# A change to a kernel

A Trainium2 kernel in raw Bass. Each change is traced through the code before it is run; then its result is given, and at the end why.

## The inputs

From the reference program:

~~~python
kernel_name = 'mk_seq_preln_d1_jaxref_r8_a2981b'
_drawn_inputs = setup_inputs
def setup_inputs(seed: int=0):
    np.random.seed(seed)
    _w = jnp.asarray
    def _L0_attn_setup():
        import jax, jax.numpy as jnp
        import numpy as np
        D_K, D_MODEL, NUM_HEADS = (64, 128, 16)
        def _xavier(key, shape):
            fan_in, fan_out = (shape[-2], shape[-1])
            limit = float(np.sqrt(6.0 / (fan_in + fan_out)))
            return jax.random.uniform(key, shape, jnp.float32, -limit, limit)
        key = jax.random.key(seed)
        kx, kq, kk, kv, ko = jax.random.split(key, 5)
        x = jax.random.normal(kx, (2, 256, D_MODEL), dtype=jnp.float32)
        w_q = _xavier(kq, (NUM_HEADS, D_MODEL, D_K))
        w_k = _xavier(kk, (NUM_HEADS, D_MODEL, D_K))
        w_v = _xavier(kv, (NUM_HEADS, D_MODEL, D_K))
        w_o = _xavier(ko, (NUM_HEADS * D_K, D_MODEL))
        return {'x': x, 'w_q': w_q, 'w_k': w_k, 'w_v': w_v, 'w_o': w_o}
    _L0_attn_in = _L0_attn_setup()
    def _L0_ffn_setup():
        import math
        import jax, jax.numpy as jnp
        import numpy as np
        B, S, D, F, E = (8, 256, 128, 512, 8)
        CAPACITY_FACTOR = 1.0
        key = jax.random.key(seed)
        k1, k2, k3, k4 = jax.random.split(key, 4)
        x = jax.random.normal(k1, (B, S, D), dtype=jnp.float32)
        Wr = jax.random.normal(k2, (D, E), dtype=jnp.float32) * (1.0 / math.sqrt(D))
        W1 = jax.random.normal(k3, (E, D, F), dtype=jnp.float32) * (1.0 / math.sqrt(D))
        W2 = jax.random.normal(k4, (E, F, D), dtype=jnp.float32) * (1.0 / math.sqrt(F))
        return {'x': x, 'Wr': Wr, 'W1': W1, 'W2': W2}
    _L0_ffn_in = _L0_ffn_setup()
    _d = {'L0_attn_x': _L0_attn_in['x'], 'L0_attn_w_q': _L0_attn_in['w_q'], 'L0_attn_w_k': _L0_attn_in['w_k'], 'L0_attn_w_v': _L0_attn_in['w_v'], 'L0_attn_w_o': _L0_attn_in['w_o'], 'L0_ffn_Wr': _L0_ffn_in['Wr'], 'L0_ffn_W1': _L0_ffn_in['W1'], 'L0_ffn_W2': _L0_ffn_in['W2']}
    _x0 = _d['L0_attn_x']
    _d['L0_attn_x'] = jax.random.normal(jax.random.fold_in(jax.random.key(seed), 1), (4, 1024, 128), dtype=_x0.dtype)
    del _x0
    return _d
def setup_inputs(seed=0):
    import zlib
    import numpy as np
    out = dict(_drawn_inputs(seed))
    spreads = {}
    factors = {}
    for name, (base, spread) in spreads.items():
        noise = np.random.default_rng([zlib.crc32(name.encode()), seed]).standard_normal(out[name].shape)
        drawn = base * np.exp(spread * noise) if base else spread * noise
        out[name] = jnp.asarray(drawn.astype(out[name].dtype))
    for name, factor in factors.items():
        out[name] = (out[name] * factor).astype(out[name].dtype)
    return out
~~~

## The kernel

This version passes the check below. Parts that the changes do not touch are left out, as marked.

~~~python
from contextlib import ExitStack
import concourse.bass as bass
from concourse import mybir
F32 = mybir.dt.float32
F32R = mybir.dt.float32r
I32 = mybir.dt.int32
U32 = mybir.dt.uint32
BF16 = mybir.dt.bfloat16
ALU = mybir.AluOpType
ACT = mybir.ActivationFunctionType
AX_X = mybir.AxisListType.X
P = 128
HALF = 512
EPS = 1e-5
OCTS = 4
def block_kernel(nc, x_in, w_q, w_k, w_v, w_o, w_r, w_1, w_2, out):
    B, S, D = x_in.shape
    H, _, DK = w_q.shape
    E, _, F = w_1.shape
# ... lines 20 to 22 left out
    KT = S // P
    HT = HALF // P
# ... lines 25 to 29 left out
    ST = CAP // P
    SCALE = 1.0 / float(DK) ** 0.5
    KC = DK + 1
# ... lines 33 to 40 left out
    W = D + 2
    slots_d = nc.dram_tensor("tokens_by_slot", (E * CAP, W), F32, kind="Internal").ap()
    out_rows = out.rearrange("b s d -> (b s) d")
    with ExitStack() as ctx:
        def sb(name, shape, dt=F32):
            return ctx.enter_context(nc.sbuf_tensor(name, shape, dt))
        def sem(name):
            return ctx.enter_context(nc.semaphore(name))
        x2 = sb("x2", [P, TT * W])[:, :].rearrange("p (t w) -> p t w", w=W)
        ring = sb("ring", [P, KT * S])
# ... lines 51 to 68 left out
        with ExitStack() as later:
            def sb_later(name, shape, dt=F32):
                return later.enter_context(nc.sbuf_tensor(name, shape, dt))
# ... lines 72 to 78 left out
        keysA = [[sb(f"keysA{i}{p}", [P, S], F32R) for p in range(2)] for i in range(2)]
        queriesA = [[sb(f"queriesA{i}{p}", [P, S], F32R) for p in range(2)] for i in range(2)]
        keysB = [[sb(f"keysB{i}{p}", [KC, S], F32R) for p in range(2)] for i in range(2)]
        queriesB = [[sb(f"queriesB{i}{p}", [KC, S], F32R) for p in range(2)] for i in range(2)]
        hT = sb("hT", [P, T])
        h2T = hT[:, 0:S]
        wst = [sb(f"wst{i}", [P, 6 * DK]) for i in range(2)]
        wo = [sb(f"wo{i}", [P, D]) for i in range(3)]
        h_high, h_low = (sb(n, [P, S], F32R) for n in ("h_high", "h_low"))
        w_high, w_low = ([sb(f"{n}{i}", [P, 4 * DK], F32R) for i in range(2)] for n in ("w_high", "w_low"))
        qk_high, qk_rest = ([sb(f"{n}{i}", [P, HALF], F32R) for i in range(2)] for n in ("qk_high", "qk_rest"))
        V = [sb(f"V{i}", [P, KT * P]) for i in range(2)]
        acc = [sb(f"acc{i}", [P, S]) for i in range(2)]
# ... lines 92 to 94 left out
        mxw = [sb(f"mxw{i}", [P, 2 * HT]) for i in range(2)]
        mxt = [sb(f"mxt{i}", [2 * HT, P], F32R) for i in range(2)]
        ones = sb("ones", [P, DK])
        XE = min(E, KT * S // (ST * W))
        def xe(e):
            at = (e % XE) * ST * W
            return ring[:, at:at + ST * W].rearrange("p (n w) -> p n w", w=W)
        def P_tile(kt, p):
            at = (2 * kt + p) * HALF
            return ring[:, at:at + HALF]
        def P_both(kt):
            return ring[:, kt * S:(kt + 1) * S]
        ps_w = ctx.enter_context(nc.psum_tensor("ps_w", [P, 2 * S], F32))
# ... lines 108 to 119 stand in the diff
        first_placed = [sem(f"first_placed{g}") for g in range(2)]
        x_loaded = [sem(f"x_loaded{b}") for b in range(B)]
        w_loaded = [sem(f"w_loaded{i}") for i in range(2)]
        wo_loaded = [sem(f"wo_loaded{i}") for i in range(3)]
# ... lines 124 to 138 left out
        qk_done = sem("qk_done")
# ... lines 140 to 146 left out
        m_done = [sem(f"m_done{p}") for p in range(2)]
        maxed = sem("maxed")
        c_turned = sem("c_turned")
        c_copied = sem("c_copied")
# ... lines 151 to 207 left out
        def turn_bank(b, g):
            return ps_s[g] if b == 0 else lent_turn
        def sums_bank(j, h):
            return lent_qk if (j, h) == (LAST, 0) else ps_s[2]
        end_heads = [[[lent_max, lent_turn]] * 2, [[lent_max, lent_turn], ps_s[0:2]]]
        end_sums = [lent_qk, ps_z]
        end_turns = [lent_qk, lent_max]
        centre_bank = [ps_s[0], ps_s[1], ps_s[2], ps_z]
# ... lines 216 to 225 stand in the diff
        CLEAR_FROM, CLEARED = 3, 2 * P
        LAST = PAIRS - 1
        def joint(j):
            return j < LAST - 1
# ... lines 230 to 250 left out
        def part_of(u):
            b, t0, nt = ROUTED[u]
            return slice(b * QT + t0, b * QT + t0 + nt)
# ... lines 254 to 262 left out
        def _(sp):
# ... lines 264 to 268 left out
            def load_weights(j, par):
                hp = j % HP
                view = wst[par][:, 0:4 * DK].rearrange("p (h t k) -> p h t k", h=2, t=2)
                if j == 0:
                    view = wst[par][:, 0:4 * DK].rearrange("p (t h k) -> p h t k", h=2, t=2)
                sp.dma_start(view[:, :, 0, :], wq_d[:, 2 * hp:2 * hp + 2, :]).then_inc(w_loaded[par], 16)
                sp.dma_start(view[:, :, 1, :], wk_d[:, 2 * hp:2 * hp + 2, :]).then_inc(w_loaded[par], 16)
                sp.dma_start(wst[par][:, 4 * DK:6 * DK].rearrange("p (h k) -> p h k", h=2),
# ... lines 277 to 282 left out
            load_weights(1, 1)
            load_wo(0)
            load_wo(1)
            load_tokens(2)
# ... lines 287 to 311 stand in the diff
                sp.dma_start(queriesB[0][1][0:DK, c].bitcast(F32),
                             first_rest_q[DK:P, c].bitcast(F32)).then_inc(first_placed[1], 16)
            def place(j, par, use):
                half, p = divmod(use, 2)
                c = slice(half * HALF, (half + 1) * HALF)
                s = use % 2
                upper_rows, lower_rows = slice(0, DK), slice(DK, P)
                hi, lo = (upper_rows, lower_rows) if p == 0 else (lower_rows, upper_rows)
                q, k = qk_high[s][0:DK, :].bitcast(F32), qk_high[s][DK:P, :].bitcast(F32)
                sp.wait_ge(qk_cast, 4 * (j - 1) + use + 1)
                if use < 3:
                    sp.dma_start(keysA[par][p][hi, c].bitcast(F32), k).then_inc(high_placed[s], 16)
                sp.dma_start(queriesA[par][p][hi, c].bitcast(F32), q).then_inc(high_placed[s], 16)
                sp.dma_start(queriesA[par][p][lo, c].bitcast(F32), q).then_inc(high_placed[s], 16)
                sp.dma_start(keysB[par][p][0:DK, c].bitcast(F32), k).then_inc(high_placed[s], 16)
                sp.wait_ge(qk_low, 4 * (j - 1) + use + 1)
                sp.dma_start(keysA[par][p][lo, c].bitcast(F32),
                             qk_rest[s][DK:P, :].bitcast(F32)).then_inc(low_placed[s], 16)
                sp.dma_start(queriesB[par][p][0:DK, c].bitcast(F32),
                             qk_rest[s][0:DK, :].bitcast(F32)).then_inc(low_placed[s], 16)
            def place_max(j, par, h):
                sp.wait_ge(c_copied, 2 * j + h + 1)
                for p in range(2):
                    sp.dma_start(queriesB[par][p][DK:KC, h * HALF:(h + 1) * HALF].bitcast(F32)
                                 .rearrange("o (t q) -> o t q", q=P),
                                 mxt[h][p * HT:(p + 1) * HT, :].bitcast(F32)).then_inc(c_placed, 16)
            def spread_sums(j):
                sp.wait_ge(recip_done, 4 * sums_no(j, 1))
                for h in range(2):
                    if j > 0:
                        sp.wait_ge(z_ready, 2 * (j - 1) + h + 1)
                    for p in range(2):
                        made = sums[p * DK + h * DK // 2:p * DK + (h + 1) * DK // 2, :]
                        for k in range(2):
                            sp.dma_start(by_sums[h][p * DK + k * DK // 2:p * DK + (k + 1) * DK // 2, :], made
                                         ).then_inc(spread[h], 16)
            def pair(j, par, b):
# ... lines 349 to 357 stand in the diff
                    load_weights(j + 2, par)
                if not last:
                    if not known(j, 0):
                        sp.wait_ge(scores_ready, 2 * UNITS * j)
                    for use in range(2 if known(j, 0) else 0, 4):
                        place(j + 1, nxt, use)
                if known(j, 0):
                    load_tokens(3)
                place_max(j, par, 1)
# ... lines 367 to 371 left out
                if not last:
                    place_max(j + 1, nxt, 0)
# ... lines 374 to 400 left out
        def _(pool):
# ... lines 402 to 409 left out
            for n in range(4):
                if n > 0:
                    pool.wait_ge(keys_filled, n)
                pool.memset(keysB[n // 2][n % 2][DK:KC, :].bitcast(F32), -1.0).then_inc(keys_filled, 1)
# ... lines 414 to 430 left out
                then(pool.tensor_tensor(y, y, t, ALU.mult))
                then(pool.tensor_tensor(t, moments[:, n, :, 0], y, ALU.mult))
                pool.tensor_scalar(t, t, -1.0, 0.0, ALU.mult, ALU.add).then_inc(root_ready, 1)
# ... lines 434 to 446 stand in the diff
                          channel_multiplier=1).then_inc(row_numbers, 1)
            def scatter(u, tiles):
                b, t0, nt = ROUTED[u]
# ... lines 450 to 458 left out
            def split_low_weights(j, par):
                pool.wait_ge(w_high_split, j - 1)
                pool.tensor_tensor(w_low[par][:, :], wst[par][:, 0:4 * DK], w_high[par][:, :].bitcast(F32),
                                   ALU.subtract).then_inc(w_low_split, 1)
            def split_low_tokens(b, g):
                pool.wait_ge(high_split, 2 * b + g + 1)
                c, at = slice(g * HALF, (g + 1) * HALF), b * S + g * HALF
                pool.tensor_tensor(h_low[:, c], hT[:, at:at + HALF], h_high[:, c].bitcast(F32),
                                   ALU.subtract).then_inc(low_split, 1)
# ... lines 468 to 509 left out
        def _(act):
            def copy_hT(b, g):
                n = 2 * b + g
                act.wait_ge(h_turned, n + 1)
                act.activation(hT[:, n * HALF:(n + 1) * HALF], turn_bank(b, g),
                               ACT.Copy).then_inc(hT_ready, 1)
            for g in range(2):
                copy_hT(0, g)
            def copy_h2T(b, g):
# ... lines 519 to 521 left out
                act.activation(h2T[:, g * HALF:(g + 1) * HALF], lent_turn, ACT.Copy).then_inc(h2T_ready, 1)
# ... lines 523 to 526 left out
            def normalise(n, b, g, tile, done):
# ... lines 528 to 531 left out
                ins.then_inc(done, 1)
# ... lines 533 to 537 left out
            def end_copy(h, k):
                at = (2 * h + k) * 2 * P
                act.wait_ge(end_turned, 2 * h + k + 1)
                act.activation(h2T[:, at:at + 2 * P], end_turns[k][:, 0:2 * P], ACT.Copy).then_inc(end_copied, 1)
            def copy_wr():
                act.wait_ge(wr_made, 1)
                act.activation(wr_c[:, :], lent_turn[:, 0:E], ACT.Copy).then_inc(wr_ready, 1)
            def clear_slots(n):
                act.wait_ge(blank_ready, 2)
# ... lines 547 to 556 stand in the diff
                if not (known(j, 1) and use < 2):
                    act.wait_ge(high_placed[s], (112 if s else 128) * (j - 1) + 64 * (use // 2))
                    act.wait_ge(qk_low, 4 * (j - 1) + use - 1)
                act.wait_ge(qk_done, 4 * j + use + 1)
                if use == 3:
                    act.activation(keysA[par][1][DK:P, HALF:S], bank[DK:P, :], ACT.Copy).then_inc(key_direct, 1)
                act.activation(qk_high[s][:, :], bank, ACT.Copy).then_inc(qk_cast, 1)
            def split_high_weights(j, par):
                act.wait_ge(w_loaded[par], 48 * (j // 2) + 48)
                act.activation(w_high[par][:, :], wst[par][:, 0:4 * DK], ACT.Copy).then_inc(w_high_split, 1)
            def split_high_tokens(b, g):
                act.wait_ge(hT_ready, 2 * b + g + 1)
                if b > 0:
                    act.wait_ge(qk_done, 4 * HP * b - 2 + 2 * g)
                c, at = slice(g * HALF, (g + 1) * HALF), b * S + g * HALF
                act.activation(h_high[:, c], hT[:, at:at + HALF], ACT.Copy).then_inc(high_split, 1)
            def copy_v(j, par, half, bank):
                act.wait_ge(v_done, 2 * j + half + 1)
                act.activation(V[par][:, half * HALF:(half + 1) * HALF], bank,
                               ACT.Copy).then_inc(v_copied, 1)
            def copy_max(j, h, bank):
                act.wait_ge(c_turned, 2 * j + h + 1)
                act.activation(mxt[h][:, :], bank[0:2 * HT, 0:P], ACT.Copy).then_inc(c_copied, 1)
            def copy_z(j, h):
# ... lines 581 to 583 left out
                act.activation(z[j % 2][h][:, :], ps_z[:, :], ACT.Copy).then_inc(z_copied, 1)
            def copy_sums_out(j, h):
# ... lines 586 to 588 left out
                elif (j, h) in ((LAST - 1, 1), (LAST, 0)):
                    act.wait_ge(z_ready, 2 * j + h)
                elif j > 0:
                    for g in range(2):
                        act.wait_ge(spread[g], 64 * j)
                act.activation(sums[:, :], sums_bank(j, h), ACT.Copy).then_inc(sums_copied, 1)
            def unit(j, oct, k):
# ... lines 596 to 601 left out
                act.activation(P_tile(kt, p), ps_s[k % 3][:, :], ACT.Exp, scale=SCALE).then_inc(exp_done, 1)
            def pair(j, par, b):
                nxt = 1 - par
                last = known(j, LAST)
                for oct in range(OCTS):
# ... lines 607 to 618 left out
                    elif oct < 2 and not last:
                        cast_qk(j + 1, nxt, 2 + oct)
# ... lines 621 to 624 left out
                    if oct in (0, 2) and not last:
                        copy_v(j + 1, nxt, oct // 2, lent_out)
                    if known(j, 0) and oct == 0:
                        cast_qk(1, 1, 2)
                    if oct == 1:
                        copy_max(j, 1, lent_max)
                    if oct == 3 and not last:
                        copy_max(j + 1, 0, lent_max)
# ... lines 633 to 644 left out
                    if early(j, 0) is not None and oct < 2:
                        first_norm(early(j, 0), oct)
                    if CLEAR_FROM <= j < CLEAR_FROM + E * CAP // CLEARED // OCTS:
                        clear_slots(OCTS * (j - CLEAR_FROM) + oct)
# ... lines 649 to 664 stand in the diff
            end_copy(0, 1)
            copy_z(LAST, 1)
            shares(B - 1)
            copy_sums_out(LAST, 1)
# ... lines 669 to 671 left out
            for e in range(E):
                act.wait_ge(w1_centred, e + 1)
                act.activation(w1_high[:, e * F:(e + 1) * F], centre_bank[e % 4], ACT.Copy).then_inc(w1_split, 1)
            def high_tokens(e):
# ... lines 676 to 678 left out
                act.activation(xeT_high[e % 2][:, :], ps_t[e % 2], ACT.Copy).then_inc(xeT_split, 1)
            ps_t = [lent_qk, lent_turn]
            high_tokens(0)
            for e in range(E):
                if e >= 2:
                    act.wait_ge(down_done, ST * (e - 1))
                for c in range(1, FC, 2):
                    act.wait_ge(up_done, e * FC + c + 1)
                    act.activation(rT[e % 2][:, c * HALF:(c + 1) * HALF], ps_s[1][:, :],
# ... lines 688 to 691 left out
        def _(dve):
# ... lines 693 to 724 left out
            def first_norm(g):
                for t in range(g * HT, (g + 1) * HT):
                    ins = dve.tensor_scalar(h_tok(0)[:, t, :], x_tile(0, t), moments[:, 0, t, 0:1],
                                            roots[:, 0, 1, t:t + 1], ALU.subtract, ALU.mult)
# ... lines 729 to 731 left out
            inverse_root(0, slice(0, QT))
# ... lines 733 to 742 left out
            def choose(u, bank):
# ... lines 744 to 748 left out
                then(dve.tensor_reduce(top, made, AX_X, ALU.max))
                dve.tensor_tensor(ex[:, t, :], made, wide(top, nt), ALU.subtract)
# ... lines 751 to 753 left out
                then(dve.tensor_reduce(first_e, marked, AX_X, ALU.min))
                dve.tensor_tensor(hot_of(u).rearrange("p (t e) -> p t e", e=E), marked, wide(first_e, nt),
                                  ALU.is_equal).then_inc(onehot_ready, 1)
            def add_totals(u):
                dve.wait_ge(onehot_ready, u + 1)
                with nc.allow_low_precision(reason="counts of at most eight tiles are exact"):
                    dve.tensor_reduce(totals[:, u, :], hot_of(u).rearrange("p (t e) -> p e t", e=E), AX_X,
                                      ALU.add).then_inc(totals_ready, 1)
            def find_slots(u, bank):
# ... lines 763 to 768 left out
                then(dve.tensor_reduce(rank, kept, AX_X, ALU.add))
# ... lines 770 to 774 left out
            def find_shares(u):
# ... lines 776 to 778 left out
                then(dve.tensor_reduce(total, ex[:, part_of(u), :], AX_X, ALU.add))
# ... lines 780 to 783 left out
            def low_qk(j, use):
                s = use % 2
                if not (j == 1 and use < 2):
                    dve.wait_ge(low_placed[s], 32 * (2 * (j - 1) + use // 2))
# ... lines 788 to 801 stand in the diff
                dve.reciprocal(sums[:, c], sums[:, c]).then_inc(recip_done, 1)
            def scale_z(j, h):
                if joint(j):
# ... lines 805 to 810 left out
            def add_out(j, h, bank):
                b = j // HP
                dve.wait_ge(wo_done, out_no(j, h))
                at = x_tiles(b, h * HT, HT)
                dve.tensor_tensor(at, bank.rearrange("p (t d) -> p t d", d=D), at, ALU.add).then_inc(wo_added, 1)
            def end_half(h):
# ... lines 817 to 821 left out
                for k in range(2):
                    tiles = range(h * HT + 2 * k, h * HT + 2 * k + 2)
                    dve.wait_ge(end_out, HT if h == 0 else tiles[-1] + 1)
                    for t in tiles:
                        c = slice((t - h * HT) * P, (t - h * HT + 1) * P)
# ... lines 827 to 830 left out
                    for t in tiles:
                        c = slice((t - h * HT) * P, (t - h * HT + 1) * P)
# ... lines 833 to 842 left out
            def end_root(h):
                n, c = 2 * B - 1, slice(h * HT, (h + 1) * HT)
# ... lines 845 to 849 left out
            def end_root_done(h):
                n, c = 2 * B - 1, slice(h * HT, (h + 1) * HT)
# ... lines 852 to 859 left out
            def pair(j, par, b):
                nxt = 1 - par
                first, last = known(j, 0), known(j, LAST)
                for oct in range(OCTS):
                    v = 8 * j + 6 + 2 * oct
                    h, qt = (1, 2) if oct == 0 else (0, 2 * oct - 2) if oct < 3 else (1, 0)
                    if not (last and oct >= 2):
                        vh, vqt = ((1, 1), (1, 3), (0, 1), (0, 3))[oct]
                        reduce_max(v - 1, vh, vqt, 1)
                        reduce_max(v - 1, vh, vqt, 0)
# ... lines 870 to 873 left out
                    if oct == 3 and known(j, LAST - 1):
                        recip(j, 0, 0)
                    if last and oct == 3:
# ... lines 877 to 883 stand in the diff
                        low_qk(j + 2, oct - 2)
                    if outputs(j, oct) is not None:
                        add_out(*outputs(j, oct), lent_out)
# ... lines 887 to 890 left out
                    if routed(j, "c") is not None and oct == 2:
                        choose(routed(j, "c"), lent_turn)
                        shift(routed(j, "c"))
                    if routed(j, "d") is not None and oct == 0:
                        find_slots(routed(j, "d"), lent_turn)
                    if not (last and oct >= 1):
                        if oct in (1, 3) and not (first and oct == 1):
                            dve.wait_ge(c_turned, 2 * j + (1 if oct == 1 else 2))
                        reduce_max(v, h, qt, 1)
                        reduce_max(v, h, qt, 0)
# ... lines 901 to 915 left out
                        add_totals(routed(j, "c"))
                    if routed(j, "d") is not None and oct == 0:
                        find_shares(routed(j, "d"))
# ... lines 919 to 931 stand in the diff
            choose(B - 1, lent_out)
            shift(B - 1)
            add_totals(B - 1)
# ... lines 935 to 943 left out
            ps_t = [lent_qk, lent_turn]
# ... lines 945 to 952 left out
            def low_tokens(e):
                dve.wait_ge(xeT_split, e + 1)
                dve.tensor_tensor(xeT_low[e % 2][:, :], ps_t[e % 2], xeT_high[e % 2][:, :].bitcast(F32),
                                  ALU.subtract).then_inc(xeT_ready, 1)
            for e in range(E):
                piece = slice(e * F, (e + 1) * F)
                dve.wait_ge(w1_split, e + 1)
                dve.tensor_tensor(w1_low[:, piece], centre_bank[e % 4], w1_high[:, piece].bitcast(F32),
                                  ALU.subtract).then_inc(w1_ready, 1)
            low_tokens(0)
            for e in range(E):
                if e >= 2:
                    dve.wait_ge(down_done, ST * (e - 1))
                for c in range(0, FC, 2):
                    dve.wait_ge(up_done, e * FC + c + 1)
                    dve.tensor_scalar(rT[e % 2][:, c * HALF:(c + 1) * HALF], ps_s[0][:, :], 0.0, None,
# ... lines 969 to 974 left out
        def _(pe):
            pe.wait_ge(consts, 3)
            pe.wait_ge(dve_consts, 4)
            def spin(times, bank=ps_z):
                for _ in range(times):
                    pe.matmul(bank[:, 0:P], ident[:, :], ident[:, :], start=True, stop=True)
            def turn_h(b, g):
                pe.wait_ge(h_ready, 2 * b + g + 1)
                for i in range(HT):
                    mm = pe.transpose(turn_bank(b, g)[:, i * P:(i + 1) * P], h_tok(b)[:, HT * g + i, :], ident[:, :])
                mm.then_inc(h_turned, 1)
            def project_qk(j, par, use, b):
                half, p = divmod(use, 2)
                w, c = slice(p * P, (p + 1) * P), slice(half * HALF, (half + 1) * HALF)
                bank = qk_bank(j, use)
                if known(j, 1):
                    pe.wait_ge(w_loaded[par], 48)
                    mm = pe.matmul(bank, wst[par][:, w], hT[:, c], start=True, stop=True)
                else:
# ... lines 994 to 997 left out
                    mm = pe.matmul(bank, w_high[par][:, w], h_high[:, c], start=False, stop=True)
                mm.then_inc(qk_done, 1)
            def project_v(j, par, half, b, bank):
                pe.wait_ge(w_loaded[par], 48 * (j // 2) + 48)
                for i in range(HT):
                    t = b * S + half * HALF + i * P
                    mm = pe.matmul(bank[:, i * P:(i + 1) * P], hT[:, t:t + P],
                                   wst[par][:, 4 * DK:6 * DK], start=True, stop=True)
                mm.then_inc(v_done, 1)
# ... lines 1007 to 1025 stand in the diff
                pe.wait_ge(key_direct, j)
            def later_highs_placed(j):
                pe.wait_ge(high_placed[1], 112 * j)
# ... lines 1029 to 1035 stand in the diff
                    for s in range(2):
                        pe.wait_ge(low_placed[s], 64 * j)
            def turn_max(j, h, bank):
                pe.wait_ge(maxed, 8 * (2 * j + h) + 8)
                pe.transpose(bank[0:2 * HT, 0:P], mxw[h][:, :], ident[:, :]).then_inc(c_turned, 1)
            def scores(j, par, oct, k):
# ... lines 1042 to 1044 left out
                if k == 0 and oct == 2 and j == 0:
                    pe.wait_ge(first_placed[1], 16 * 3)
# ... lines 1047 to 1053 left out
                c = slice(h * HALF, (h + 1) * HALF)
                t = slice(kt * P, (kt + 1) * P)
                pe.matmul(ps_s[k % 3][:, :], keysA[par][p][:, t], queriesA[par][p][:, c], start=True, stop=False)
                pe.matmul(ps_s[k % 3][:, :], keysB[par][p][:, t], queriesB[par][p][:, c], start=False,
                          stop=True).then_inc(scores_ready, 1)
            def values(j, par, oct):
# ... lines 1060 to 1067 stand in the diff
                    kt = 4 * (oct % 2) + i
                    pe.wait_ge(exp_done, 2 * UNITS * j + 8 * oct + 2 * i + 2)
                    for p in range(2):
                        mm = pe.matmul(ps_z[p * DK:(p + 1) * DK, :],
                                       V[par][:, kt * P + p * DK:kt * P + (p + 1) * DK], P_tile(kt, p),
                                       start=(kt == 0), stop=(kt == KT - 1))
                mm.then_inc(pv_done, 1)
            def sums_by_pe(j, h, tiles):
                for kt in tiles:
                    for p in range(2):
                        pe.matmul(sums_bank(j, h)[p * DK:(p + 1) * DK, :], ones[:, :], P_tile(kt, p),
                                  start=(kt == KT - LAST_BY_PE), stop=False)
            def softmax_sums(j, h, by_pe=0):
                bank = sums_bank(j, h)
                pe.wait_ge(summed, 7 * (2 * j + h) + 7 - by_pe)
                if joint(j):
                    for p in range(2):
                        for half in range(2):
                            at = p * DK + half * DK // 2
                            mm = pe.matmul(bank[at:at + DK // 2, :], ones[:, 0:DK // 2],
                                           acc[half][:, p * HALF:(p + 1) * HALF], start=True, stop=True)
                    mm.then_inc(sums_done, 1)
                    return
                for p in range(2):
                    mm = pe.matmul(bank[p * DK:(p + 1) * DK, :], ones[:, :], acc[h][:, p * HALF:(p + 1) * HALF],
                                   start=(by_pe == 0), stop=True)
                mm.then_inc(sums_done, 1)
            def project_out(j, h, bank):
# ... lines 1096 to 1099 left out
                for i in range(HT):
                    mm = pe.matmul(bank[:, i * P:(i + 1) * P], z[j % 2][h][:, i * P:(i + 1) * P], wo[j % 3][:, :],
                                   start=True, stop=True)
                mm.then_inc(wo_done, 1)
            def turn_h2(b, g):
                pe.wait_ge(wo_added, 2 * HP * (b + 1))
                pe.wait_ge(residual_ready, b + 1)
                for i in range(HT):
                    mm = pe.transpose(lent_turn[:, i * P:(i + 1) * P], x_tile(b, HT * g + i), ident[:, :])
                mm.then_inc(h2_turned, 1)
            def make_logits(u, bank, tiles):
# ... lines 1111 to 1118 left out
                for t in tiles:
                    mm = pe.matmul(bank[:, t * E:(t + 1) * E], h2T[:, (t0 + t) * P:(t0 + t + 1) * P], wr_c[:, :],
                                   start=True, stop=True)
                if tiles[-1] == nt - 1:
                    mm.then_inc(logits_done, 1)
            def end_turn_sums(h):
# ... lines 1125 to 1127 left out
                for i in range(HT):
                    mm = pe.transpose(end_sums[h][:, i * P:(i + 1) * P], sums[:, i * P:(i + 1) * P], ident[:, :])
                mm.then_inc(sums_turned, 1)
            def end_project(h, tiles):
                pe.wait_ge(wo_loaded[LAST % 3], 16 * (LAST // 3) + 16)
                pe.wait_ge(z_copied, 2 * LAST + h + 1)
                for i in tiles:
                    for p in range(2):
                        r = slice(p * DK, (p + 1) * DK)
                        mm = pe.matmul(end_heads[h][i // 2][p][:, i * P:(i + 1) * P], z[LAST % 2][h][r, i * P:(i + 1) * P], wo[LAST % 3][r, :],
                                       start=True, stop=True)
                    mm.then_inc(end_out, 1)
            def end_turn(h, k):
# ... lines 1141 to 1143 left out
                for i in range(2):
                    mm = pe.transpose(end_turns[k][:, i * P:(i + 1) * P],
                                      x_tile(B - 1, h * HT + 2 * k + i), ident[:, :])
                mm.then_inc(end_turned, 1)
            def count_ranks(u, bank):
# ... lines 1149 to 1154 left out
                for t in range(nt - 1):
                    one = hot_of(u)[:, t * E:(t + 1) * E].rearrange("p (o e) -> p o e", o=1)
                    mm = pe.matmul(made[:, t + 1:nt, :], ones_b[:, :], one.to_broadcast([P, nt - 1 - t, E]),
                                   start=False, stop=(u == 0 and t == nt - 2), skip_group_check=True)
                for w in range(u):
                    mm = pe.matmul(made, ones_b[:, :], totals[:, w:w + 1, :].to_broadcast([P, nt, E]),
                                   start=False, stop=(w == u - 1), skip_group_check=True)
                mm.then_inc(ranks_done, 1)
            def pair(j, par, b):
                nxt = 1 - par
                first, last = known(j, 0), known(j, LAST)
                next_b, second_b = (j + 1) // HP, (j + 2) // HP
                for oct in range(OCTS):
# ... lines 1168 to 1176 left out
                    if not last and oct < 2:
                        pe.wait_ge(maxed, all_out - 1)
                        project_qk(j + 1, nxt, 1 if first and oct == 0 else 2 + oct, next_b)
                    if oct >= 2 and not known(j, LAST - 1, LAST):
                        pe.wait_ge(maxed, all_out - 1)
# ... lines 1182 to 1185 left out
                    if c is not None and oct == 2:
                        pe.wait_ge(maxed, all_out - 1)
# ... lines 1188 to 1190 left out
                    if not (last and oct >= 2):
                        pe.wait_ge(maxed, all_out)
                    if not last and oct in (0, 2):
                        project_v(j + 1, nxt, oct // 2, next_b, lent_out)
# ... lines 1195 to 1202 left out
                    if known(j, B) and oct == 0:
                        pe.wait_ge(wr_loaded, 16)
                        pe.wait_ge(centre_ready, 1)
                        pe.matmul(lent_turn[:, 0:E], centre[:, :], wr[:, :], start=True, stop=True).then_inc(wr_made, 1)
                    if c is not None and oct == 2:
                        make_logits(c, lent_turn, range(HT, QT))
                    if routed(j, "d") is not None and oct == 0:
                        count_ranks(routed(j, "d"), lent_turn)
                    if oct == 1:
                        turn_max(j, 1, lent_max)
                    if not last and oct == 3:
                        turn_max(j + 1, 0, lent_max)
# ... lines 1215 to 1218 left out
                    if visits:
# ... lines 1220 to 1237 left out
                        if oct in (1, 3):
                            pe.wait_ge(c_copied, 2 * j + 2 + oct // 2)
# ... lines 1240 to 1243 left out
                    def visit(v, second):
                        if oct == 0:
                            max_scores(v, par, 1, 2 + second)
                        elif oct < 3:
                            max_scores(v, nxt, 0, 2 * oct - 2 + second)
                        else:
                            max_scores(v, nxt, 1, second)
# ... lines 1251 to 1260 left out
                    if visits:
                        visit(v + 1, 1)
            spin(16)
            for g in range(2):
# ... lines 1265 to 1291 stand in the diff
            pe.wait_ge(wo_added, 2 * LAST)
            make_logits(B - 1, lent_out, range(HT))
            sums_by_pe(LAST, 1, range(KT - 1, KT))
            count_ranks(B - 1, lent_out)
# ... lines 1296 to 1300 left out
            spin(12, ps_s[2])
# ... lines 1302 to 1314 left out
            ps_t = [lent_qk, lent_turn]
            def turn_tokens(e):
# ... lines 1317 to 1319 left out
                for i in range(ST):
                    mm = pe.transpose(ps_t[e % 2][:, i * P:(i + 1) * P], xe(e)[:, i, 0:D], ident[:, :])
                mm.then_inc(xe_turned, 1)
            def down(e):
                for st in range(ST):
# ... lines 1325 to 1327 left out
                    for c in range(FC):
                        if st == 0:
                            pe.wait_ge(relu_done[c % 2], FC // 2 * e + c // 2 + 1)
                        mm = pe.matmul(down_bank(st),
                                       rT[e % 2][:, c * HALF + st * P:c * HALF + (st + 1) * P],
                                       w2_sb[:, (c * E + e) * D:(c * E + e + 1) * D], start=(c == 0), stop=(c == FC - 1))
                    mm.then_inc(down_done, 1)
# ... lines 1335 to 1337 left out
            for e in range(E):
                pe.wait_ge(xeT_ready, e + 1)
                for c in range(FC):
# ... lines 1341 to 1343 left out
                    w = slice(e * F + c * P, e * F + (c + 1) * P)
                    pe.matmul(ps_s[n % 2][:, :], w1_low[:, w], xeT_high[e % 2][:, :], start=True, stop=False)
                    pe.matmul(ps_s[n % 2][:, :], w1_high[:, w], xeT_low[e % 2][:, :], start=False, stop=False)
                    pe.matmul(ps_s[n % 2][:, :], w1_high[:, w], xeT_high[e % 2][:, :], start=False,
# ... lines 1348 to 1368 left out
~~~

## The check

Each version is built for the chip and then run in the instruction-level simulator with its race detector on. The run must end, and the outputs must be finite and agree with the reference within bounds. A version can fail by a data race, a semaphore race, a deadlock, NaN or inf, wrong values, a read of memory that it has not written, or a refusal by the build. The simulator fills memory that was never written with NaN and refuses most reads of bytes that still belong to an earlier tile.

## Change 1, to the kernel above

~~~diff
--- before.py
+++ after.py
@@ -108,12 +108,12 @@
         ps_m = [ctx.enter_context(nc.psum_tensor(f"ps_m{i}", [P, S], F32)) for i in range(2)]
         ps_s = [ps_w[:, i * HALF:(i + 1) * HALF] for i in range(3)]
         ps_z = ps_w[:, 3 * HALF:4 * HALF]
-        ps_v = [[m[:, :] for m in ps_m], [ps_w[:, 0:S], ps_w[:, S:2 * S]]]
         lent_qk, lent_turn = ps_m[1][:, 0:HALF], ps_m[1][:, HALF:S]
         lent_out, lent_max = ps_m[0][:, 0:HALF], ps_m[0][:, HALF:S]
         x_first = sem("x_first")
         keys_filled = sem("keys_filled")
         first_cast = sem("first_cast")
+        first_cast_by_dve = sem("first_cast_by_dve")
         first_copied = sem("first_copied")
         first_key_low = sem("first_key_low")
         first_low = sem("first_low")
@@ -216,10 +216,10 @@
         def down_bank(st):
             return [ps_z, lent_out][st % 2][:, 0:P]
         def qk_bank(j, use):
-            return {(1, 0): ps_s[1], (1, 2): lent_turn}.get((j, use), lent_qk)
-        first_k = [ps_m[0][:, g * HALF:(g + 1) * HALF] for g in range(2)]
-        first_q = [ps_m[1][:, 0:HALF], ps_z]
-        first_keys = ring[:, 0:S]
+            return {(1, 0): ps_s[2], (1, 2): lent_turn}.get((j, use), lent_qk)
+        first_k = [ps_s[g] for g in range(2)]
+        first_q = [ps_s[2], ps_z]
+        first_keys, first_queries = (ring[:, k * S:(k + 1) * S] for k in range(2))
         first_rest_k, first_rest_q = (a[:, :].bitcast(F32R) for a in acc)
         block = ctx.enter_context(nc.Block())
         LAST_BY_PE = 2
@@ -287,25 +287,25 @@
             load_wo(2)
             def place_first():
                 own = [slice(0, DK), slice(DK, P)]
-                sp.wait_ge(first_cast, 4)
+                sp.wait_ge(first_cast, 3)
+                sp.wait_ge(first_cast_by_dve, 3)
                 for p in range(2):
                     sp.dma_start(keysB[0][p][0:DK, :].bitcast(F32),
                                  keysA[0][p][own[p], :].bitcast(F32)).then_inc(first_placed[0], 16)
                 for g in range(2):
                     c = slice(g * HALF, (g + 1) * HALF)
-                    sp.wait_ge(first_cast, 6 + 2 * g)
+                    sp.wait_ge(first_cast, (3, 5)[g])
                     for p in range(2):
                         sp.dma_start(queriesA[0][p][own[1 - p], c].bitcast(F32),
                                      queriesA[0][p][own[p], c].bitcast(F32)).then_inc(first_placed[g], 16)
-                    if g == 0:
-                        sp.wait_ge(first_low, 2)
-                        sp.dma_start(queriesB[0][1][0:DK, c].bitcast(F32),
-                                     first_rest_q[own[1], c].bitcast(F32)).then_inc(first_placed[g], 16)
-                        sp.wait_ge(first_key_low, 4)
-                        for p in range(2):
-                            sp.dma_start(keysA[0][p][own[1 - p], :].bitcast(F32),
-                                         first_rest_k[own[p], :].bitcast(F32)).then_inc(first_placed[0], 16)
-                        place_max(0, 0, 0)
+                sp.wait_ge(first_key_low, 4)
+                for p in range(2):
+                    sp.dma_start(keysA[0][p][own[1 - p], :].bitcast(F32),
+                                 first_rest_k[own[p], :].bitcast(F32)).then_inc(first_placed[0], 16)
+                sp.wait_ge(first_low, 2)
+                sp.dma_start(queriesB[0][1][0:DK, 0:HALF].bitcast(F32),
+                             first_rest_q[own[1], 0:HALF].bitcast(F32)).then_inc(first_placed[0], 16)
+                place_max(0, 0, 0)
             def place_first_rest():
                 c = slice(HALF, S)
                 sp.wait_ge(first_low, 4)
@@ -349,9 +349,9 @@
                 nxt = 1 - par
                 last = known(j, LAST)
                 if known(j, 0):
-                    for use in range(2):
-                        place(1, nxt, use)
+                    place(1, nxt, 0)
                     place_first_rest()
+                    place(1, nxt, 1)
                     sp.dma_start(wr[:, :], w_r).then_inc(wr_loaded, 16)
                 if not known(j, LAST - 1, LAST):
                     sp.wait_ge(v_done, 2 * j + 2)
@@ -434,13 +434,19 @@
             def residual(b):
                 pool.wait_ge(h_ready, 2 * b + 2)
                 pool.tensor_tensor(x_tiles(b), x_tiles(b), h_tok(b), ALU.add).then_inc(residual_ready, 1)
+            def first_remainders(copied, to, copies, high, c, done, count):
+                pool.wait_ge(first_copied, copied)
+                for p, r in enumerate((slice(0, DK), slice(DK, P))):
+                    pool.tensor_tensor(to[p][r, c], copies[r, c], high[0][p][r, c].bitcast(F32),
+                                       ALU.subtract).then_inc(done, 1)
+                    pool.wait_ge(done, count + p + 1)
+            halves = [slice(g * HALF, (g + 1) * HALF) for g in range(2)]
+            pool.wait_ge(first_cast_by_dve, 3)
             for g in range(2):
-                pool.wait_ge(first_copied, g + 1)
-                c = slice(g * HALF, (g + 1) * HALF)
-                for p, r in enumerate((slice(0, DK), slice(DK, P))):
-                    pool.tensor_tensor(first_rest_k[r, c], first_keys[r, c], keysA[0][p][r, c].bitcast(F32),
-                                       ALU.subtract).then_inc(first_key_low, 1)
-                    pool.wait_ge(first_key_low, 2 * g + p + 1)
+                first_remainders(g + 1, [first_rest_k] * 2, first_keys, keysA, halves[g], first_key_low, 2 * g)
+            for g in range(2):
+                first_remainders(g + 3, [queriesB[0][0], first_rest_q], first_queries, queriesA, halves[g],
+                                 first_low, 2 * g)
             residual(0)
             def number_rows():
                 pool.iota(x2[:, :, W - 1].bitcast(I32), pattern=[[P, TT]], base=0,
@@ -547,10 +553,13 @@
                 act.dma_start(slots_d[n * CLEARED:(n + 1) * CLEARED, :].rearrange("(p n) w -> p n w", p=P),
                               blank[:, :].rearrange("p (o w) -> p o w", o=1).to_broadcast([P, CLEARED // P, W])
                               ).then_inc(slots_cleared, 16)
-            def cast_first(done, bank, to, c):
+            def cast_first(done, bank, to, c, heads):
                 act.wait_ge(qk_done, done)
-                for p, r in enumerate((slice(0, DK), slice(DK, P))):
+                for p in heads:
+                    r = slice(p * DK, (p + 1) * DK)
                     act.activation(to[0][p][r, c], bank[r, :], ACT.Copy).then_inc(first_cast, 1)
+            def copy_first(to, bank):
+                act.activation(to, bank, ACT.Copy).then_inc(first_copied, 1)
             def cast_qk(j, par, use):
                 s = use % 2
                 bank = qk_bank(j, use)
@@ -649,16 +658,18 @@
                     if routed(j, "c") is not None and oct == 3:
                         shares(routed(j, "c"))
             first_half, second_half = slice(0, HALF), slice(HALF, S)
-            cast_first(1, first_k[0], keysA, first_half)
-            cast_first(2, first_k[1], keysA, second_half)
-            cast_first(3, first_q[0], queriesA, first_half)
-            for g in range(2):
-                act.activation(first_keys[:, g * HALF:(g + 1) * HALF], first_k[g], ACT.Copy).then_inc(first_copied, 1)
-            cast_first(4, first_q[1], queriesA, second_half)
-            copy_max(0, 0, ps_s[0])
-            copy_v(0, 0, 0, ps_s[2])
+            cast_first(1, first_q[0], queriesA, first_half, [0])
+            cast_first(2, first_k[0], keysA, first_half, [0])
+            cast_first(3, first_k[1], keysA, second_half, [0])
+            copy_first(first_keys[:, first_half], first_k[0])
+            copy_first(first_keys[:, second_half], first_k[1])
+            copy_first(first_queries[:, first_half], first_q[0])
+            cast_first(4, first_q[1], queriesA, second_half, range(2))
+            copy_first(first_queries[:, second_half], first_q[1])
+            copy_v(0, 0, 0, ps_s[0])
+            copy_v(0, 0, 1, ps_s[1])
             cast_qk(1, 1, 0)
-            copy_v(0, 0, 1, ps_s[0])
+            copy_max(0, 0, ps_z)
             in_order(act, pair)
             act.wait_ge(logits_done, B - 1)
             end_copy(0, 0)
@@ -788,14 +799,12 @@
                 dve.wait_ge(qk_cast, 4 * (j - 1) + use + 1)
                 dve.tensor_tensor(qk_rest[s][:, :], qk_bank(j, use), qk_high[s][:, :].bitcast(F32),
                                   ALU.subtract).then_inc(qk_low, 1)
-            def low_first(cast, bank, high, rest, c):
-                for p, r in enumerate((slice(0, DK), slice(DK, P))):
-                    dve.wait_ge(first_cast, cast + p + 1)
-                    dve.tensor_tensor(rest[p][r, c], bank[r, :], high[0][p][r, c].bitcast(F32),
-                                      ALU.subtract).then_inc(first_low, 1)
-            def reduce_max(v, h, qt, p, banks=0):
+            def cast_first(done, bank, to, c):
+                dve.wait_ge(qk_done, done)
+                dve.tensor_copy(to[0][1][DK:P, c], bank[DK:P, :]).then_inc(first_cast_by_dve, 1)
+            def reduce_max(v, h, qt, p):
                 dve.wait_ge(m_done[p], v + 1)
-                dve.tensor_reduce(mxw[h][:, p * HT + qt:p * HT + qt + 1], ps_v[banks][p], AX_X, ALU.max).then_inc(maxed, 1)
+                dve.tensor_reduce(mxw[h][:, p * HT + qt:p * HT + qt + 1], ps_m[p][:, :], AX_X, ALU.max).then_inc(maxed, 1)
             def recip(j, h, quarter):
                 c = slice(quarter * P, (quarter + 1) * P)
                 dve.wait_ge(sums_copied, sums_no(j, h))
@@ -877,7 +886,6 @@
                         end_half(0)
                     if first and oct == 0:
                         low_qk(1, 1)
-                        low_first(6, first_q[1], queriesA, [queriesB[0][0], first_rest_q], slice(HALF, S))
                     if oct < 2 and not last:
                         low_qk(j + 1, 2 + oct)
                     if oct >= 2 and not known(j, LAST - 1, LAST):
@@ -919,13 +927,14 @@
                     if known(j, 2) and oct == 1:
                         dve.tensor_scalar(centre[:, :], ident[:, :], -1.0 / D, None, ALU.add).then_inc(centre_ready, 1)
             first_half, second_half = slice(0, HALF), slice(HALF, S)
-            low_first(4, first_q[0], queriesA, [queriesB[0][0], first_rest_q], first_half)
-            for v in range(4):
+            cast_first(1, first_q[0], queriesA, first_half)
+            cast_first(2, first_k[0], keysA, first_half)
+            cast_first(3, first_k[1], keysA, second_half)
+            for v in range(5):
+                if v == 4:
+                    low_qk(1, 0)
                 for p in (1, 0):
-                    reduce_max(v, 0, v, p, 1 - v % 2)
-            for p in (1, 0):
-                reduce_max(4, 1, 0, p)
-            low_qk(1, 0)
+                    reduce_max(v, v // HT, v % HT, p)
             in_order(dve, pair)
             end_root(0)
             end_root_done(0)
@@ -1007,19 +1016,24 @@
             def project_first(w, c, bank):
                 pe.wait_ge(w_loaded[0], 48)
                 pe.matmul(bank, wst[0][:, w], hT[:, c], start=True, stop=True).then_inc(qk_done, 1)
-            def max_scores(v, par, h, qt, banks=0):
+            def max_scores(v, par, h, qt):
                 at = h * HALF + qt * P
-                if v >= 4:
-                    pe.wait_ge(maxed, 2 * v)
-                elif v >= 2:
-                    pe.wait_ge(maxed, 2 * (v - 1))
+                pe.wait_ge(maxed, 2 * v)
                 for kh in range(2):
                     for p in (1, 0):
                         r = slice(p * DK, (p + 1) * DK)
-                        mm = pe.matmul(ps_v[banks][p][:, kh * HALF:(kh + 1) * HALF], queriesA[par][p][r, at:at + P],
+                        mm = pe.matmul(ps_m[p][:, kh * HALF:(kh + 1) * HALF], queriesA[par][p][r, at:at + P],
                                        keysA[par][p][r, kh * HALF:(kh + 1) * HALF], start=True, stop=True)
                         if kh == 1:
                             mm.then_inc(m_done[p], 1)
+            def first_visit(v, p):
+                at, r = v * P, slice(p * DK, (p + 1) * DK)
+                if v > 0:
+                    pe.wait_ge(maxed, 2 * v - p)
+                for kh in range(2):
+                    mm = pe.matmul(ps_m[p][:, kh * HALF:(kh + 1) * HALF], queriesA[0][p][r, at:at + P],
+                                   keysA[0][p][r, kh * HALF:(kh + 1) * HALF], start=True, stop=True)
+                mm.then_inc(m_done[p], 1)
             def highs_placed(j):
                 pe.wait_ge(high_placed[0], 128 * j)
                 pe.wait_ge(high_placed[1], 112 * j - 48)
@@ -1029,7 +1043,7 @@
             def operands_placed(j):
                 if j == 0:
                     pe.wait_ge(first_placed[0], 16 * 7)
-                    pe.wait_ge(first_low, 2)
+                    pe.wait_ge(first_low, 4)
                     pe.wait_ge(qk_low, 1)
                     pe.wait_ge(keys_filled, 4)
                 else:
@@ -1060,8 +1074,6 @@
                 h = oct // 2
                 if oct == 0:
                     pe.wait_ge(v_copied, 2 * j + 2)
-                if oct == 0 and j == 0:
-                    pe.wait_ge(first_low, 4)
                 if oct % 2 == 0 and not (known(j, 0) and oct == 0):
                     pe.wait_ge(z_copied, 2 * j + h)
                 for i in range(4):
@@ -1265,27 +1277,34 @@
                 turn_h(0, g)
             first_half, second_half = slice(0, HALF), slice(HALF, S)
             pe.wait_ge(hT_ready, 1)
+            project_first(slice(0, P), first_half, first_q[0])
             project_first(slice(P, 2 * P), first_half, first_k[0])
             pe.wait_ge(hT_ready, 2)
             project_first(slice(P, 2 * P), second_half, first_k[1])
-            project_first(slice(0, P), first_half, first_q[0])
-            pe.wait_ge(first_cast, 6)
-            max_scores(0, 0, 0, 0, 1)
-            pe.wait_ge(first_low, 2)
+            project_first(slice(0, P), second_half, first_q[1])
+            pe.wait_ge(first_cast_by_dve, 3)
+            first_visit(0, 1)
+            pe.wait_ge(first_cast, 3)
+            first_visit(0, 0)
+            first_visit(1, 1)
+            first_visit(1, 0)
+            pe.wait_ge(first_copied, 1)
+            project_v(0, 0, 0, 0, ps_s[0])
+            first_visit(2, 1)
+            first_visit(2, 0)
             pe.wait_ge(first_copied, 2)
-            max_scores(1, 0, 0, 1)
-            for v in range(2, 4):
-                max_scores(v, 0, 0, v, 1 - v % 2)
-            pe.wait_ge(maxed, 6)
-            project_first(slice(0, P), second_half, first_q[1])
-            project_v(0, 0, 0, 0, ps_s[2])
-            turn_max(0, 0, ps_s[0])
-            pe.wait_ge(first_cast, 8)
-            max_scores(4, 0, 1, 0)
+            project_v(0, 0, 1, 0, ps_s[1])
+            first_visit(3, 1)
+            first_visit(3, 0)
+            pe.wait_ge(first_copied, 3)
             project_qk(1, 1, 0, 0)
-            pe.wait_ge(c_copied, 1)
-            project_v(0, 0, 1, 0, ps_s[0])
-            max_scores(5, 0, 1, 1)
+            pe.wait_ge(first_cast, 5)
+            first_visit(4, 1)
+            first_visit(4, 0)
+            pe.wait_ge(first_copied, 4)
+            turn_max(0, 0, ps_z)
+            first_visit(5, 1)
+            first_visit(5, 0)
             pe.wait_ge(v_copied, 2)
             in_order(pe, pair)
             sums_by_pe(LAST, 1, range(KT - LAST_BY_PE, KT - 1))
~~~

### Trace

1. The hunks in order.
   - Declarations: `ps_v` goes; semaphore `first_cast_by_dve` is added.
   - Banks: `qk_bank(1,0)` becomes ps_s[2], `first_k` ps_s[0..1], `first_q` [ps_s[2], ps_z]; `first_queries` = ring[S:2S].
   - SP: `place_first` waits and order; `place_first_rest` moves before `place(1,nxt,1)`.
   - Pool: remainders of both keys and queries.
   - ACT: `cast_first` by heads, `copy_first`, new prologue order.
   - DVE: `cast_first` replaces `low_first`; `low_qk(1,0)` precedes visit 4; `reduce_max` uses ps_m only.
   - PE: `first_visit`, simpler `max_scores`, `operands_placed` waits `first_low` 4, `values` loses that wait, prologue reordered.

2. Counts on qk_done. PE issues q0, k0, k1, q1, so qk_done is 1, 2, 3, 4. Both engines name 1 for first_q[0], 2 for first_k[0], 3 for first_k[1], and ACT names 4 for first_q[1]. `project_qk(1,1,0,0)` makes 5, and `cast_qk(1,1,0)` waits 4+0+1 = 5. They agree.

3. Bank reuse at the start. `turn_bank(0,g)` is ps_s[g]. k0 overwrites ps_s[0] after hT_ready 1, k1 overwrites ps_s[1] after hT_ready 2. q1 enters ps_z, where only PE's `spin` wrote before. The later overwrites:
   - V half 0 into ps_s[0]: after first_cast_by_dve 3 and first_copied 1. ACT is FIFO, so its k0 cast is done too.
   - V half 1 into ps_s[1]: after first_copied 2.
   - project_qk into ps_s[2]: after first_copied 3, the q0 copy.
   - turn_max into ps_z: after first_copied 4, the q1 copy.
   
   Each old reader is closed by a wait.

4. Visit operands. `first_visit(0,1)` reads rows 64:128 of queriesA[0][1] first half and of keysA[0][1]; DVE's three copies wrote those and the wait is 3. `first_visit(0,0)` reads rows 0:64; ACT's first_cast 1, 2, 3 are q0, k0, k1 of head 0. Visits 4 and 5 start at columns 512 and 640, the second half of queries, both heads cast by ACT at first_cast 4 and 5; PE waits 5.

5. Visit pacing. DVE reduces p=1 then p=0, so maxed is 2v+1 and 2v+2 after visit v. `pe.wait_ge(maxed, 2 * v - p)`: for v=1, p=1 waits 1 and p=0 waits 2; for v=3, 5 and 6; for v=5, 9 and 10. Each is the reduce of the preceding visit in that ps_m[p]. turn_max waits 8, the four visits of h=0. m_done rises once per visit and p, matching v+1. DVE writes columns v//4, v%4, so v=4 is h=1, qt=0; `pair` continues with v-1 = 5 at (1,1).

6. Does the reorder close a wait cycle? DVE reaches `low_qk(1,0)` after visit 3 and needs qk_cast 1. ACT gets there after two copy_v, which need both project_v; PE has issued those before visit 3. project_qk follows visit 3, needing first_copied 3 and SP's w_loaded[1] 48. Visit 4 waits maxed 7 and 8, already supplied. turn_max then feeds copy_max, last on ACT. Visit 5 waits maxed 9, after low_qk. No cycle.

7. SP. Waits 3 and 3 cover keysB's sources and the first half of queriesA. g=1 waits first_cast 5. first_placed[0] gets 2+2+2+1 = 7 increments, matching 16*7; first_placed[1] gets 2+1 = 3, matching 16*3. `place(1,nxt,0)` needs qk_cast and qk_low 1, both in the prologue. Moving `place_first_rest` forward adds only first_low 4, which Pool delivers without SP.

8. Pool. Keys g waits first_copied 1, 2 and queries 3, 4; by ACT order the corresponding high parts of ACT are complete, and first_cast_by_dve 3 covers DVE's rows. The q1 lower rows are ACT's, before first_copied 4. The targets are queriesB[0][0] rows 0:64 and first_rest_q rows 64:128, the same buffers as formerly. All operands are SBUF, which Pool can use. Each instruction's increment is waited: 2g+p+1 gives 1..4 for both semaphores.

9. Does the exp overwrite ring[S:2S] while Pool reads `first_queries`? `operands_placed(0)` now waits first_low 4, and exp follows scores. ring[0:S] is held by first_placed[0] 112, behind first_key_low 4. `values` may therefore drop its wait. Its former object, DVE reading ps_z, is also gone.

10. PE's wait c_copied 1 is removed. Does `values` overwrite ps_z under `copy_max(0,0,ps_z)`? `values` waits exp_done 2, and the exps follow copy_max on ACT, a strict FIFO. Closed. The scores writing ps_s[2] are held by qk_low 1, those in ps_s[0..1] by v_copied 2.

11. DVE skips the c_turned wait at `first and oct == 1` before rewriting mxw[0]. turn_max(0,0) now comes after visit 4, not before. DVE has by then reduced visit 5, whose m_done follows turn_max in PE program order, and the Trainium skill's TensorE page says MATMULs complete in order. Closed.

12. PSUM sharing between ACT and DVE. The two casts of one bank read rows 0:64 and 64:128, different quadrants, which the skill's PSUM page allows. The old code also had DVE's low_first p=0 beside ACT's cast p=1 in one bank. `copy_first` is different: ACT reads all 128 rows of ps_s[0] with no wait on first_cast_by_dve. Can it meet DVE's copy of rows 64:128? No semaphore orders them. The skill counts two reads in one bank and quadrant as a collision in the same cycle. By program position, ACT's copy of k0 comes after its k1 cast, which needs qk_done 3, while DVE's k0 copy starts at qk_done 2. By the skill's cycle table DVE takes (120+512)/0.96, about 660 ns, and ACT's cast (172+512)/1.2, about 570 ns. The copy of k1 is about 1140 ns after qk_done 3, past DVE's end, unless DVE lags. No bytes are changed by either, so values are unaffected; actual overlap is unlikely.

13. Legality: tensor_copy from fp32 PSUM to an F32R SBUF tile, both starting at partition 64, on DVE, which can read PSUM. One semaphore is added. No printed use of ps_v or low_first remains.

14. Weighing: counts, bank handovers and ring reuse close. The riskiest access is ACT's whole-bank `copy_first` beside DVE's cast, two reads which no semaphore orders but which the prologue's spacing keeps apart; every write over those banks is held by first_cast_by_dve 3 and first_copied. A pass is the likelier result, with a bank conflict as the remaining risk.

Verdict before the run: it passes the check (chance of passing: 70 in 100).

### Result

The version failed with a data race.

~~~text
PsumBankConflict: PSUM bank conflict (core 0): Activation READ(ps_w) and the earlier DVE READ(ps_w) both use PSUM bank 0, partitions 64-95, and nothing orders them: the earlier instruction is DVE instruction #43 and engine Activation is only synchronized with DVE instructions through #39.
Prior Instruction I-7861 : DVE TensorCopy wait:S[qk_done]>=2 out=[dt.float32r@keysA01_set+65536:[[1024, 64], [1, 512]]] in=[dt.float32@ps_w_set+131072:[[2048, 64], [1, 512]]]  update:S[first_cast_by_dve]++1
Current Instruction I-3738 : ACT Activation out=[dt.float32@ring_set:[[8192, 128], [1, 512]]] in=[dt.float32@ps_w_set:[[2048, 128], [1, 512]], 0, 1, 0] func=ActivationFunctionType.Copy  update:S[first_copied]++1
~~~

## Trying a fix

Step 12 found this: ACT's `copy_first` of `first_k[0]` reads bank 0 while DVE's `TensorCopy` (#43, `qk_done` >= 2) may still read partitions 64-95; ACT is synchronized only through #39. One `first_cast_by_dve` wait for 3 before the copies also covers the same slip on `first_k[1]` and `first_q[0]`.

~~~diff
--- before.py
+++ after.py
@@ -662,4 +662,5 @@
             cast_first(2, first_k[0], keysA, first_half, [0])
             cast_first(3, first_k[1], keysA, second_half, [0])
+            act.wait_ge(first_cast_by_dve, 3)
             copy_first(first_keys[:, first_half], first_k[0])
             copy_first(first_keys[:, second_half], first_k[1])
~~~

The count 3 covers DVE's reads of `first_q[0]`, `first_k[0]` and `first_k[1]`, so all three whole-bank copies follow them. Those casts need only `qk_done` 1 to 3, which PE supplies without any `first_copied`, so no wait cycle arises. The split casts use different quadrants, and `first_q[1]` is read by ACT alone. The remaining risk is a later ordering fault, in the reordered prologue or left-out lines, that this stop hid. Chance of passing: 80 in 100.

The patched version passed the check.

The pass confirms that one wait cures the fault: all three DVE casts now precede ACT's whole-bank copies. It is slightly wider than the first copy needs, where a count of 2 would do, so that copy gives up its possible overlap with DVE's cast of `first_k[1]`. The run does not test the waits for `first_k[1]` and `first_q[0]` alone, and the patched version was not run on a chip.

## Why change 1 failed

The rule that decides is the check's own, stated in its message: two engines' uses of one PSUM bank and quadrant need an order, reads included. Before the change DVE read the key banks only for the maxima, after PE had waited for ACT's copies, and `low_first` waited for ACT's cast. The Trainium skill's PSUM page reports overlapping ScalarE and VectorE reads there as a `PSUM_COLLISION` error with mostly wrong data; harm needs overlap.

The trace in hindsight. Step 12 reached the exact pair, wrote "No semaphore orders them", and then closed it with estimated durations, calling overlap "unlikely". The race detector asks for an order, so a time margin closes nothing.

The estimate was loose too: it started DVE's copy of `first_k[0]` at `qk_done` 2, though the cast of `first_q[0]` stands ahead of it on the same engine.

"No bytes are changed by either, so values are unaffected" was false: the Trainium skill's PSUM page says colliding readers mostly get wrong data.

Step 14 repeated the error by ranking this as a remaining risk to a pass. Step 3 looked only at writes that reuse a bank. The counts of steps 2 and 4 hold, and they show that the three DVE casts need no more than `qk_done` 3, so the patched version's wait closes no cycle.

To carry over. When a second engine starts to read or write a PSUM bank that another engine also reads or writes in the same 32-partition quadrant, look for a semaphore path between the two accesses, two reads included; a gap estimated from instruction times is not an order.
